# A change to a kernel

A Trainium2 kernel in raw Bass. Each change is traced through the code before it is run; then its result is given, and at the end why.

## The kernel

This version passes the check below. Parts that the changes do not touch are left out, as marked.

~~~python
from contextlib import ExitStack
import concourse.bass as bass
from concourse import mybir
F32 = mybir.dt.float32
F32R = mybir.dt.float32r
I32 = mybir.dt.int32
U32 = mybir.dt.uint32
U8 = mybir.dt.uint8
ACT = mybir.ActivationFunctionType
ALU = mybir.AluOpType
AX_X = mybir.AxisListType.X
P = 128
EPS = 1e-5
MASKED = -1000000000.0
NEG_HUGE = -3.0e38
def at(i, n=1):
    return bass.ds(i, n)
def wait(eng, sem, value):
    if isinstance(value, int) and value <= 0:
        return
    eng.wait_ge(sem, value)
def decoder_kernel(nc, io, dims):
    B, S, D, S2, DI, NST, TAPS, E, HF = dims
    KD = D // P
    KI = DI // P
    T = S // P
    G = B * T
    KC = -(-S2 // P)
    S2_LAST = S2 - (KC - 1) * P
    CH = -(-S2 // 4)
    CHUNKS = [(c * CH, min(S2, (c + 1) * CH)) for c in range(4)]
    KH = -(-HF // P)
    H_LAST = HF - (KH - 1) * P
    HH = HF // 2
    NT = (2 * B * S + E * (P - 1)) // P
    ffn_sorted = nc.dram_tensor("ffn_sorted", [NT * P, D], F32).ap()
    xn3_dram = nc.dram_tensor("xn3_dram", [G * P, D], F32).ap()
    b_dram = nc.dram_tensor("b_dram", [B, NST * S], F32).ap()
    top = ExitStack()
    with top:
        def sem(name):
            return top.enter_context(nc.semaphore(name))
        def buf(ctx, name, shape, dt=F32):
            return ctx.enter_context(nc.sbuf_tensor(name, shape, dt))
# ... lines 45 to 49 left out
STEADY = {
# ... lines 51 to 68 left out
FILL = {
# ... lines 70 to 76 left out
FIRST = {
# ... lines 78 to 83 left out
LAST = {
# ... lines 85 to 98 left out
DRAIN = {
# ... lines 100 to 111 left out
def mixer_phase(nc, io, dims, env, sem, buf):
    B, S, D, S2, DI, NST, TAPS, E, HF = dims
    KD, KI, T, KC = env["KD"], env["KI"], env["T"], env["KC"]
# ... lines 115 to 117 left out
    STEPS = KI * NST
    NPT = -(-KC // 4)
    NAV = -(-KC // 2)
    NB = 4
    HS = 8
    DS = 2
    QCH = len(CHUNKS)
    with ExitStack() as ctx:
        def sb(name, shape, dt=F32):
            return buf(ctx, name, shape, dt)
        def ps(name):
            return ctx.enter_context(nc.psum_tensor(name, [P, 512], F32))
# ... lines 130 to 179 left out
        CONV_BANKS = (pm[1], pm[0], pm[1], pm[0])
        RES_BANKS = (pm[1], pm[0], pm[1], pm[0])
        DT_BANKS = (pm[1], pm[0], pm[0], pm[0])
        xn_m = sim[:, 1, 0:T * D].rearrange("p (t d) -> p t d", t=T)
        XN = (xn_m, xn, xn)
# ... lines 185 to 198 left out
        LN = [{k: sem(f"ln{i}_{k}") for k in ("stat", "mv", "var", "log", "r0", "newton", "xn", "tr", "xT")}
              for i in range(3)]
        XNT = (xnT_m, xnT_a, xnT_a)
        LN_BANKS = (pm, pa, pa)
        def rows(b, t):
            return x_all[:, b * T + t, :]
        def of_row(t, b, j):
            return t[:, (b % 2) * KI + j, :]
        def ln_statistics(dve, i, b):
            s, (stat, mv, var, log, r, tmp) = LN[i], ln_buf[i]
            for t in range(T):
                nc.vector.bn_stats(stat[:, t, :], rows(b, t)).then_inc(s["stat"], 1)
            dve.wait_ge(s["stat"], b * T + T)
            for t in range(T):
                nc.vector.bn_aggr(mv[:, t, :], stat[:, t, :]).then_inc(s["mv"], 1)
            dve.wait_ge(s["mv"], b * T + T)
            nc.vector.tensor_scalar(var[:], mv[:, :, 1], EPS, None, ALU.add).then_inc(s["var"], 1)
        def ln_root(act, i, b):
            s, (stat, mv, var, log, r, tmp) = LN[i], ln_buf[i]
            act.wait_ge(s["var"], b + 1)
            nc.scalar.activation(log[:], var[:], ACT.Ln).then_inc(s["log"], 1)
            act.wait_ge(s["log"], b + 1)
            nc.scalar.activation(r[:], log[:], ACT.Exp, scale=-0.5).then_inc(s["r0"], 1)
# ... lines 222 to 235 left out
        def ln_transpose(pe, i, b, k):
            for t in range(T):
                pe.wait_ge(LN[i]["xn"], b * T + t + 1)
                last = nc.tensor.transpose(LN_BANKS[i][k][:, t * P:(t + 1) * P], XN[i][:, t, k * P:(k + 1) * P], ident[:])
            last.then_inc(LN[i]["tr"], 1)
        def ln_evacuate(act, i, b):
            for k in range(KD):
                act.wait_ge(LN[i]["tr"], b * KD + k + 1)
                nc.scalar.copy(XNT[i][:, k, :], LN_BANKS[i][k][:]).then_inc(LN[i]["xT"], 1)
        with nc.Block() as block:
            @block.sync
            def _(sp):
# ... lines 248 to 265 left out
                def context(b):
                    wait(sp, av_mm, b * T)
                    wait(sp, s_mm, b * QCH * T)
                    wait(sp, ctx_ld, b * 48)
                    full = (KC - 1) * P
                    sp.dma_start(ctx_t[:], io["ctxT"][b].rearrange("(k p) s -> p k s", p=P)).then_inc(ctx_ld, 16)
                    sp.dma_start(ctx_n[:, 0:KC - 1, :], io["ctx"][b, 0:full, :].rearrange(
                        "(c p) d -> p c d", p=P)).then_inc(ctx_ld, 16)
                    sp.dma_start(ctx_n[0:S2_LAST, KC - 1, :], io["ctx"][b, full:S2, :]).then_inc(ctx_ld, 16)
                def load_mask(b, q):
                    wait(sp, pick_ok, b * QCH * T + QCH * (q - 1))
                    wait(sp, mask_ld, 16 * (b * T + q))
                    sp.dma_start(mask[:, q % 2, 0:S2], io["mask"][b, q * P:(q + 1) * P, :]).then_inc(mask_ld, 16)
                def store_b(b):
                    sp.wait_ge(b_ev, b + 1)
                    sp.dma_start(b_dram[b].rearrange("(n s) -> n s", n=NST), b_row).then_inc(b_st, 16)
                def load_b(b, c):
                    sp.wait_ge(b_st, 16 * (b + 1))
                    n = NST // NB
                    wait(sp, u_ok, b * STEPS - NST + n * (c + 1))
                    wait(sp, b_ld, 16 * (b * NB + c))
                    sp.dma_start(b_all[:, c * n:(c + 1) * n, :], b_dram[at(b), c * n * S:(c + 1) * n * S].to_broadcast(
                        (P, n * S)).rearrange("p (n s) -> p n s", n=n)).then_inc(b_ld, 16)
                def store_tokens(b):
                    for t in range(T):
                        sp.wait_ge(LN[2]["xn"], b * T + t + 1)
                        sp.dma_start(xn3_dram[at(b * S + t * P, P), :], xn[:, t, :]).then_inc(tok_st, 16)
                store_b(0)
                for c in range(NB):
# ... lines 295 to 321 left out
            def _(pool):
# ... lines 323 to 336 left out
                def times_x(b, j):
                    pool.wait_ge(dt_ok, b * KI + j + 1)
                    wait(pool, yg_ok, b * KI + j - 1)
                    nc.gpsimd.tensor_tensor(dtx[:, j % 2, :], dt_[:, j % 2, :], of_row(xs, b, j), ALU.mult).then_inc(dtx_ok, 1)
                def body(b, scan, inp, att_, when):
                    a, m = b - 1, b + 1
                    for i in range(STEPS):
                        j, n = divmod(i, NST)
                        if scan:
                            if j == 0 and n % (NST // NB) == 0:
                                pool.wait_ge(b_ld, 16 * (b * NB + n // (NST // NB) + 1))
                            if n == 0:
                                pool.wait_ge(dtx_ok, b * KI + j + 1)
                            wait(pool, scan_ok, b * STEPS + i - 1)
                            nc.gpsimd.tensor_tensor(u[:, i % 2, :], dtx[:, j % 2, :], b_all[:, n, :],
                                                    ALU.mult).then_inc(u_ok, 1)
# ... lines 353 to 381 left out
            def _(act):
                def exp_and_ln():
                    nc.scalar.preload_act_table_set("natural_log_exp_and_others")
                exp_and_ln()
                def softplus(b, j):
                    act.wait_ge(dt_mm, b * KI + j + 1)
                    wait(act, dt_ok, b * KI + j)
                    if j == 0:
                        act.wait_ge(b_st, 16 * (b + 1))
                    z, e, n = DT_BANKS[j], dt_[:, j % 2, :], 3 * (b * KI + j)
                    nc.scalar.activation(e, z[:], ACT.Abs, bias=b_dt[:, j:j + 1]).then_inc(sp_step, 1)
                    nc.scalar.activation(sp_pos[:], z[:], ACT.Relu, bias=b_dt[:, j:j + 1]).then_inc(pos_ok, 1)
                    act.wait_ge(sp_step, n + 1)
                    nc.scalar.activation(e, e, ACT.Exp, scale=-1.0).then_inc(sp_step, 1)
                    act.wait_ge(sp_step, n + 2)
                    nc.scalar.activation(e, e, ACT.Ln, bias=1.0).then_inc(sp_step, 1)
                def copy_sums(b, j):
                    act.wait_ge(sum_ok, b * STEPS + NST * (j + 1))
                    nc.scalar.copy(dtx[:, j % 2, :], ysum[:]).then_inc(yT_ok, 1)
                def silus(m):
                    act.wait_ge(conv_step, (TAPS - 1) * (m * KI + KI))
                    for j in range(KI):
                        nc.scalar.activation(of_row(xs, m, j), of_row(xs, m, j), ACT.Silu).then_inc(silu_ok, 1)
                    act.wait_ge(res_ev, m * KI + KI)
                    for j in range(KI):
                        nc.scalar.activation(of_row(gate, m, j), of_row(gate, m, j), ACT.Silu).then_inc(res_ok, 1)
                    exp_and_ln()
                def body(b, scan, inp, att_, when):
                    a, m = b - 1, b + 1
                    exp_and_ln()
                    for i in range(STEPS):
                        j, n = divmod(i, NST)
                        if scan:
                            if i == 0 and not att_:
                                act.wait_ge(a_ok, 1)
                            if n == 0:
                                act.wait_ge(dt_ok, b * KI + j + 1)
                            wait(act, scan_ok, b * STEPS + i - DS + 1)
                            nc.scalar.activation(da[i % DS][:], dt_[:, j % 2, :], ACT.Exp,
                                                 scale=a_neg[:, j, n:n + 1]).then_inc(da_ok, 1)
# ... lines 422 to 504 left out
            def _(dve):
                def set_up_biases():
                    dve.wait_ge(ones_ok, 1)
                    dve.wait_ge(wa_ld, 16 * 9)
                    for k in range(KD):
                        nc.vector.tensor_scalar(bk_b[:, k, :], ones, b_qkv[:, 1, k:k + 1], None, ALU.mult).then_inc(bias_b, 1)
                        nc.vector.tensor_scalar(bv_b[:, k, :], ones, b_qkv[:, 2, k:k + 1], None, ALU.mult).then_inc(bias_b, 1)
                def set_up_products():
                    dve.wait_ge(setup_mm, 1)
                    flat = "p k d -> p (k d)"
                    nc.vector.tensor_copy(w_qk[:].rearrange(flat), pa[0][:, 0:KD * D]).then_inc(setup_ok, 1)
                    nc.vector.tensor_copy(w_vo[:].rearrange(flat), pa[1][:, 0:KD * D]).then_inc(setup_ok, 1)
                    nc.vector.tensor_copy(c_vo[:], pv[:, 0:D]).then_inc(setup_ok, 1)
                    nc.vector.tensor_copy(wq_bk[:], pv[:, D:D + KD]).then_inc(setup_ok, 1)
                    nc.vector.tensor_copy(bq_k[:], pv[:, D + KD:D + 2 * KD]).then_inc(setup_ok, 1)
                    nc.vector.tensor_scalar(neg_c0[:], pv[:, D + 2 * KD:D + 2 * KD + 1], -1.0, MASKED, ALU.mult,
                                            ALU.add).then_inc(setup_ok, 1)
                    dve.wait_ge(setup_ok, 6)
                def convolve(m, j):
                    x_ps, n = CONV_BANKS[j], (TAPS - 1) * (m * KI + j)
                    if isinstance(m, int) and m == 0:
                        dve.wait_ge(wi_ld, 48)
                    dve.wait_ge(tap_ok, m * KI + j + 1)
                    for s in range(1, TAPS):
                        if s > 1:
                            dve.wait_ge(conv_step, n + s - 1)
                        tail = of_row(xs, m, j)[:, s:S]
                        nc.vector.scalar_tensor_tensor(
                            out=tail, in0=x_ps[:, 0:S - s], scalar=w_conv[:, j, TAPS - 1 - s:TAPS - s],
                            in1=tail, op0=ALU.mult, op1=ALU.add).then_inc(conv_step, 1)
                def add_softplus(b, j):
                    dve.wait_ge(pos_ok, b * KI + j + 1)
                    dve.wait_ge(sp_step, 3 * (b * KI + j + 1))
                    nc.vector.tensor_tensor(dt_[:, j % 2, :], sp_pos[:], dt_[:, j % 2, :], ALU.add).then_inc(dt_ok, 1)
                def read_out(b, j):
                    dve.wait_ge(back_mm, b * KI + j + 1)
                    nc.vector.scalar_tensor_tensor(out=dtx[:, j % 2, :], in0=of_row(xs, b, j), scalar=d_skip[:, j:j + 1],
                                                   in1=ysum[:], op0=ALU.mult, op1=ALU.add).then_inc(y_ok, 1)
                    dve.wait_ge(y_ok, b * KI + j + 1)
                    if isinstance(b, int) and b == 0 and j == 0:
                        dve.wait_ge(res_st, 16)
                        dve.wait_ge(res_st, 16)
                    dve.wait_ge(res_ok, b * KI + j + 1)
                    nc.vector.tensor_tensor(yg[:, j, :], dtx[:, j % 2, :], of_row(gate, b, j), ALU.mult).then_inc(yg_ok, 1)
                def pick(a, q, c):
                    lo, hi = CHUNKS[c]
                    if c == 0:
                        dve.wait_ge(inv_ok, a * T + q + 1)
                    dve.wait_ge(s_mm, a * QCH * T + QCH * q + c + 1)
                    nc.vector.copy_predicated(sim[:, q % 2, lo:hi], mask[:, q % 2, lo:hi], pa[c % 2][:, 0:hi - lo]).then_inc(pick_ok, 1)
                def maximum(a, q):
                    dve.wait_ge(pick_ok, a * QCH * T + QCH * (q + 1))
                    nc.vector.reduce_max(row_max[:, q:q + 1], sim[:, q % 2, :], AX_X).then_inc(max_ok, 1)
                    dve.wait_ge(max_ok, a * T + q + 1)
                    nc.vector.tensor_scalar(row_max[:, q:q + 1], row_max[:, q:q + 1], -1.0, None,
                                            ALU.mult).then_inc(nmax_ok, 1)
                def body(b, scan, inp, att_, when):
                    a, m = b - 1, b + 1
                    for i in range(STEPS):
                        j, n = divmod(i, NST)
                        if scan:
                            dve.wait_ge(da_ok, b * STEPS + i + 1)
                            dve.wait_ge(u_ok, b * STEPS + i + 1)
                            wait(dve, sum_ok, b * STEPS + i - HS + 1)
                            if not att_ and i == HS - 4:
                                set_up_products()
# ... lines 571 to 606 left out
                        if att_:
# ... lines 608 to 610 left out
                            if i == when["ln_a_norm"]:
                                wait(dve, tok_st, 16 * T * a)
                                ln_normalise(dve, 1, a)
                            if i == when["row_const"]:
# ... lines 615 to 648 left out
            def _(pe):
# ... lines 650 to 670 left out
                def keep_warm(count, bank):
                    for _ in range(count):
                        nc.tensor.transpose(bank[:, 0:P], ident[:], ident[:])
                def project_in(m, j, k, bank, done):
                    last = nc.tensor.matmul(bank[:], w_in[:, k, j * P:(j + 1) * P], xnT_m[:, k, :],
                                            start=k == 0, stop=k == KD - 1)
                    if k == KD - 1:
                        last.then_inc(done, 1)
                def project_dt(b, j, k):
                    last = nc.tensor.matmul(DT_BANKS[j][:], w_dt[:, k, j * P:(j + 1) * P], of_row(xs, b, k),
                                            start=k == 0, stop=k == KI - 1)
                    if k == KI - 1:
                        last.then_inc(dt_mm, 1)
                def sum_state(b, i):
                    if i % NST == 0:
                        wait(pe, y_ok, b * KI + i // NST)
                    pe.wait_ge(scan_ok, b * STEPS + i + 1)
                    n = i % NST
                    for t in range(T):
                        last = nc.tensor.matmul(ysum[:, t * P:(t + 1) * P], h[:, i % HS, t * P:(t + 1) * P], ident[:],
                                                is_transpose=True, start=n == 0 and t == 0, stop=n == NST - 1 and t == T - 1)
                    last.then_inc(sum_ok, 1)
                def turn_sums(b, j):
                    pe.wait_ge(yT_ok, b * KI + j + 1)
                    for t in range(T):
                        last = nc.tensor.transpose(ysum[:, t * P:(t + 1) * P], dtx[:, j % 2, t * P:(t + 1) * P], ident[:])
                    last.then_inc(back_mm, 1)
                def sum_states(b, i, scan, att_, when):
                    def summed(n):
                        return max(0, min(2 * (n - when["y_turn"] - 1), n))
# ... lines 701 to 712 left out
                def mamba_in(b, i, scan, att_, when):
# ... lines 714 to 723 left out
                    for j in range(KI):
                        for k in range(KD):
                            if i == when["in_proj"][j][k]:
# ... lines 727 to 730 left out
                                elif j == 1 and k == 0 and scan:
                                    pe.wait_ge(pos_ok, b * KI + 2)
                                elif j >= 2 and k == 0:
                                    pe.wait_ge(conv_step, (TAPS - 1) * (m * KI + j - 1))
                                project_in(m, j, k, CONV_BANKS[j], ip_mm)
                    for j in range(KI):
                        for k in range(KD):
                            if i == when["res_proj"][j][k]:
                                if k == 0 and j == 0:
                                    pe.wait_ge(conv_step, (TAPS - 1) * (m * KI + 3))
                                elif k == 0 and j == 1 and scan:
                                    pe.wait_ge(pos_ok, b * KI + 3)
                                elif k == 0 and j == 1:
                                    pe.wait_ge(conv_step, (TAPS - 1) * (m * KI + 4))
                                elif k == 0:
                                    pe.wait_ge(res_ev, m * KI + j - 1)
                                project_in(m, KI + j, k, RES_BANKS[j], res_mm)
# ... lines 748 to 765 left out
                def mamba_rest(b, i, inp, att_, when):
                    for k in range(KI):
                        if i == when["dt_proj"][1][k]:
                            if k == 0 and inp:
                                pe.wait_ge(LN[0]["xT"], (b + 1) * KD + 1)
                            elif k == 0:
                                pe.wait_ge(pos_ok, b * KI)
                            project_dt(b, 1, k)
                        if i == when["dt_proj"][2][k]:
                            if k == 0 and inp:
                                pe.wait_ge(conv_step, (TAPS - 1) * ((b + 1) * KI + 4))
                            elif k == 0:
                                pe.wait_ge(pos_ok, b * KI + 2)
                            project_dt(b, 2, k)
                        if i == when["dt_proj"][3][k]:
                            if k == 0 and inp:
                                pe.wait_ge(res_ev, (b + 1) * KI + 4)
                            elif k == 0:
                                pe.wait_ge(pos_ok, b * KI + 3)
                            project_dt(b, 3, k)
                def attention(a, i, scan, inp, when):
                    b = a + 1
                    for t in range(T):
                        if i == when["out_proj"][t]:
                            if t == 0:
                                pe.wait_ge(yg_ok, a * KI + KI)
                                wait(pe, LN[2]["xT"], a * KD)
                            for j in range(KI):
                                last = nc.tensor.matmul(pa[t // 2][:, t % 2 * D:t % 2 * D + D], yg[:, j, t * P:(t + 1) * P],
# ... lines 795 to 801 left out
                    if i == when["query_const"]:
                        pe.wait_ge(LN[1]["xT"], a * KD + KD)
                        wait(pe, r_ok, a)
                        for t in range(T):
                            for k in range(KD):
# ... lines 807 to 816 left out
                    for q in range(T):
                        for c in range(QCH):
                            if i == when["score"][q][c]:
                                lo, hi = CHUNKS[c]
                                if q == 0 and c == 0:
                                    pe.wait_ge(q_ok, a * KD + KD)
                                    pe.wait_ge(ctx_ld, 48 * (a + 1))
                                if c >= 2:
                                    pe.wait_ge(pick_ok, QCH * (a * T + q) + c - 1)
                                elif q == 1:
                                    pe.wait_ge(pick_ok, QCH * a * T + c + 3)
                                elif q >= 2:
                                    pe.wait_ge(pt_ok, NPT * (a * T + q - 2) + c + 3)
                                for k in range(KD):
                                    last = nc.tensor.matmul(pa[c % 2][:, 0:hi - lo], xnT_a[:, k, q * P:(q + 1) * P],
                                                            ctx_t[:, k, lo:hi], start=k == 0, stop=k == KD - 1)
                                last.then_inc(s_mm, 1)
                        for g in range(NPT):
                            if i == when["p_turn"][q][g]:
                                if g == 0:
                                    pe.wait_ge(exp_ok, a * T + q + 1)
                                if g >= 2:
                                    pe.wait_ge(pt_ok, NPT * (a * T + q) + g - 1)
                                elif q < T - 1:
                                    pe.wait_ge(pick_ok, QCH * (a * T + q + 1) + g + 3)
                                else:
                                    pe.wait_ge(pt_ok, NPT * (a * T + q - 1) + g + 3)
                                for c in range(4 * g, min(4 * g + 4, KC)):
                                    w = P if c < KC - 1 else S2_LAST
                                    last = nc.tensor.transpose(pa[g % 2][0:w, (c - 4 * g) * P:(c - 4 * g + 1) * P],
                                                               sim[:, q % 2, c * P:c * P + w], ident[:])
                                last.then_inc(pt_mm, 1)
                        for g in range(NAV):
                            if i == when["av"][q][g]:
                                if q > 0 and g == 0:
                                    pe.wait_ge(x2_ok, a * T + q)
                                elif g == 0:
                                    pe.wait_ge(c_ok, a + 1)
                                pe.wait_ge(pt_ok, NPT * (a * T + q) + g // 2 + 1)
                                for c in range(2 * g, min(2 * g + 2, KC)):
                                    w = P if c < KC - 1 else S2_LAST
                                    for k in range(KD):
                                        last = nc.tensor.matmul(pv[:, k * P:(k + 1) * P], ctx_n[0:w, c, k * P:(k + 1) * P],
# ... lines 860 to 883 left out
                def body(b, scan, inp, att_, when):
                    for i in range(STEPS):
                        if not scan and not att_ and i == 0:
                            pe.wait_ge(id_ok, 1)
                        keep_warm(when["warm"].get(i, 0), pm[1] if att_ else da[0])
                        if scan or att_ and i < NST:
                            sum_states(b, i, scan, att_, when)
                        if att_:
                            attention(b - 1, i, scan, inp, when)
                        if scan:
                            mamba_rest(b, i, inp, att_, when)
                        if inp:
                            mamba_in(b, i, scan, att_, when)
                body(-1, False, True, False, FILL)
                body(0, True, True, False, FIRST)
                for b in range(1, B - 1):
                    body(b, True, True, True, STEADY)
                body(B - 1, True, False, True, LAST)
                body(B, False, False, True, DRAIN)
def routed_ffn_phase(nc, io, dims, env, sem, buf):
    B, S, D, S2, DI, NST, TAPS, E, HF = dims
    KD, G, KH, H_LAST, HH, NT = (env[k] for k in ("KD", "G", "KH", "H_LAST", "HH", "NT"))
    x_all, ident, scores = env["x_all"], env["ident"], env["scores"]
    ffn_sorted, xn3_dram = env["ffn_sorted"], env["xn3_dram"]
    NGU = KD * HF
    NW = 2 * NGU + KH * D
    PARTS = ((0, 2 * NGU), (2 * NGU, NW))
    COLS = NT + NT % 2
    LOOP = NT + 2
    WLD = 16 * 5
    with ExitStack() as ctx:
        def sb(name, shape, dt=F32):
            return buf(ctx, name, shape, dt)
        w_raw = sb("w_raw", [P, 2, NW])
        w_hi = sb("w_hi", [P, 2 * NW], F32R)
        w_lo = sb("w_lo", [P, 2 * NW], F32R)
        tok_in = sb("tok_in", [P, 2, D])
        tok = sb("tok", [P, NT, D])
        tokT_hi = sb("tokT_hi", [P, 2, KD * P], F32R)
        tokT_lo = sb("tokT_lo", [P, 2, KD * P], F32R)
        act_ = sb("act_", [P, HF])
        hid = sb("hid", [P, 2, KH * P])
        hidT_hi = sb("hidT_hi", [P, KH, P], F32R)
        hidT_lo = sb("hidT_lo", [P, KH, P], F32R)
        y_sb = sb("y_sb", [P, 2, D])
        tri = sb("tri", [P, P])
        ones = sb("ones2", [P, P])
        iot = sb("iot", [P, P], I32)
        iot_f = sb("iot_f", [P, P])
        num = sb("num", [P, G], I32)
        num_f = sb("num_f", [P, G])
# ... lines 935 to 940 left out
        w_top = sb("w_top", [P, 2, G])
        first = sb("first", [P, 2, G])
        w_low = sb("w_low", [P, 2, G])
        w_part = sb("w_part", [P, 2, G])
# ... lines 945 to 948 left out
        both = sb("both", [P, G, E])
# ... lines 950 to 963 left out
        y_two = tok[:, 0:G, :]
        place_row = w_lo[:, NW:NW + 2 * G * P].rearrange("p (k g m) -> p k g m", k=2, g=G)
        place_tile = w_lo[:, 0:2 * G * COLS].rearrange("p (k g t) -> p k g t", k=2, g=G)
        hot_tile = tok[:].rearrange("p i d -> p (i d)")[:, 0:2 * G * COLS].rearrange("p (k g t) -> p k g t", k=2, g=G)
        tile_end = sb("tile_end", [1, E + 4], I32)
        silu_scrap = sb("silu_scrap", [P, 1])
        pool_scrap2 = sb("pool_scrap2", [P, 16])
        def ps(name, n=512):
            return ctx.enter_context(nc.psum_tensor(name, [P, n], F32))
        ps_g = [ps("ps_g0"), ps("ps_g1")]
        ps_u = [ps("ps_u0"), ps("ps_u1")]
        ps_x, ps_h0, ps_h1, ps_y = ps("ps_x"), ps("ps_h0"), ps("ps_h1"), ps("ps_y")
        iota_ok, tri_zero, tri_ok, one_ok = (sem(n) for n in ("iota_ok", "tri_zero", "tri_ok", "one_ok"))
        step, mask_ok, rank_mm, pos_ok2, tab_ok = (sem(n) for n in ("step", "mask_ok", "rank_mm", "pos_ok2", "tab_ok"))
        tile_hot, row_hot, id_mm, id_ok = (sem(n) for n in ("tile_hot", "row_hot", "id_mm", "tok_id_ok"))
        out_st = sem("out_st")
        first_ld, wts_ld = ([sem(f"{n}{p}") for p in range(2)] for n in ("first_ld", "wts_ld"))
        hi_ok, w_ok = sem("hi_ok"), sem("w_ok")
        tile_ld, y_st = ([sem(f"{n}{p}") for p in range(2)] for n in ("tile_ld", "y_st"))
        PAIRS = 4
        tok_ld = [sem(f"tok_ld{n}") for n in range(PAIRS)]
        AHEAD = 4
        def so_far(i, p):
            return i * 8 + 16 - 8 * p
        x_mm, xT_hi, xT_lo, gu_mm, silu2_ok, hid_ok, h_mm, hT_hi, hT_lo, y_mm, y_ok2 = (
            sem(n) for n in ("x_mm", "xT_hi", "xT_lo", "gu_mm", "silu2_ok", "hid_ok", "h_mm", "hT_hi", "hT_lo", "y_mm",
                             "y_ok2"))
        low_ld, up_ld, comb = sem("low_ld"), [sem(f"up_ld{g}") for g in range(G // 2)], sem("comb")
        low_in = sem("low_in")
        def load_expert(eng, e, p, done):
            w, full, last = w_raw[:, p, :], (KH - 1) * P, NW - D
            for n, src in enumerate((io["w1T"], io["w2T"])):
                eng.dma_start(w[:, n * NGU:(n + 1) * NGU].rearrange("p (k h) -> p k h", k=KD),
                              src[at(e)].rearrange("a (k p) h -> p (a k) h", p=P)).then_inc(done, 16)
            eng.dma_start(w[:, 2 * NGU:last].rearrange("p (c d) -> p c d", d=D),
                          io["w3T"][at(e), 0:full, :].rearrange("a (c p) d -> p (a c) d", p=P)).then_inc(done, 16)
            for half in range(2):
                eng.dma_start(w[half * H_LAST:(half + 1) * H_LAST, last:NW],
                              io["w3T"][at(e), full:HF, :].rearrange("a p d -> p (a d)")).then_inc(done, 16)
        def gathered(i):
            return 32 * (i // (2 * PAIRS) + 1) - (16 if i == NT - 1 and NT % 2 else 0)
        def reload(eng, e, p, done):
            eng.wait_ge(w_ok, 2 * e + 2)
            load_expert(eng, e + 2, p, done)
        with nc.Block() as block:
            @block.sync
            def _(sp):
                load_expert(sp, 0, 0, first_ld[0])
                load_expert(sp, 1, 1, first_ld[1])
                def load(i, q):
                    come = gathered(i) if isinstance(i, int) else (i - q) * (16 // PAIRS) + 32
                    sp.wait_ge(tok_ld[q // 2], come)
                    sp.dma_start(tok_in[:, q % 2, :], tok[:, at(i), :].rearrange("p a d -> p (a d)")
                                 ).then_inc(tile_ld[q % 2], 16)
                def store(i, p):
                    sp.wait_ge(y_ok2, i + 1)
                    sp.dma_start(ffn_sorted[at(i * P, P), :], y_sb[:, p, :]).then_inc(y_st[p], 16)
                for e in range(2):
                    reload(sp, e, e, first_ld[e])
                def store_and_load(i, q):
                    store(i, q % 2)
                    load(i + AHEAD, (q + AHEAD) % GROUP)
                GROUP = 2 * PAIRS
                LAST = (NT - AHEAD) // GROUP * GROUP
# ... lines 1028 to 1040 left out
            def _(pool):
# ... lines 1042 to 1051 left out
                def split(e, p):
                    for n, (lo, hi) in enumerate(PARTS):
                        nc.gpsimd.tensor_copy(w_hi[:, p * NW + lo:p * NW + hi], w_raw[:, p, lo:hi]).then_inc(hi_ok, 1)
                        pool.wait_ge(hi_ok, 2 * e + n + 1)
                        take_wait()
                        nc.gpsimd.tensor_tensor(w_lo[:, p * NW + lo:p * NW + hi], w_raw[:, p, lo:hi],
                                                w_hi[:, p * NW + lo:p * NW + hi].bitcast(F32), ALU.subtract).then_inc(w_ok, 1)
                taken = [0]
                def take_wait():
                    k = taken[0] % 16
                    nc.gpsimd.tensor_tensor(pool_scrap2[:, k:k + 1], ident[:, 0:1], ident[:, 0:1], ALU.mult)
                    taken[0] += 1
                def next_expert(e, p, loaded, count):
                    last_tile = pool.value_load(tile_end[0:1, at(e - 2)], min_val=1, max_val=NT)
                    pool.wait_ge(y_mm, last_tile)
                    take_wait()
                    pool.wait_ge(loaded, count)
                    take_wait()
                    split(e, p)
# ... lines 1071 to 1084 left out
                        reload(pool, 2 * j + p, p, wts_ld[p])
                for p in range(2):
                    next_expert(E - 2 + p, p, wts_ld[p], WLD * (E // 2 - 2))
                def fetch(y, k, done):
                    for g in range(G):
                        pool.indirect_dma_start(y[:, g, :], None, ffn_sorted,
                                                bass.IndirectOffsetOnAxis(ap=pos[:, k, g:g + 1], axis=0)).then_inc(done(g), 16)
                def stored(n):
                    for p in range(2):
                        stores = pool.value_load(tile_end[0:1, E + 2 * p + n:E + 2 * p + n + 1], min_val=1, max_val=NT)
                        pool.wait_ge(y_st[p], stores * 16)
                        take_wait()
                pool.wait_ge(pos_ok2, 1)
                stored(0)
                fetch(y_one, 0, lambda g: low_ld)
                stored(1)
                fetch(y_two, 1, lambda g: up_ld[g // 2])
            @block.scalar
            def _(act):
                def round_tokens(i, p):
                    act.wait_ge(x_mm, i + 1)
                    wait(act, gu_mm, 2 * (i - 1))
                    nc.scalar.copy(tokT_hi[:, p, :], ps_x[:, 0:KD * P]).then_inc(xT_hi, 1)
                def silu(i):
                    for c in range(2):
                        act.wait_ge(gu_mm, 2 * i + c + 1)
                        wait(act, hid_ok, 2 * (i - 1) + c + 1)
                        nc.scalar.activation(act_[:, c * HH:(c + 1) * HH], ps_g[c][:, 0:HH], ACT.Silu).then_inc(silu2_ok, 1)
                def round_hidden(i):
                    act.wait_ge(h_mm, 2 * i + 2)
                    wait(act, y_mm, i)
                    nc.scalar.copy(hidT_hi[:, 0:4, :], ps_h0[:].rearrange("p (c m) -> p c m", c=4)).then_inc(hT_hi, 1)
                    nc.scalar.copy(hidT_hi[:, 4:KH, :], ps_h1[:, 0:(KH - 4) * P].rearrange("p (c m) -> p c m", m=P)
                                   ).then_inc(hT_hi, 1)
                for p in range(2):
                    act.wait_ge(first_ld[p], WLD)
                    for lo, hi in PARTS:
                        nc.scalar.copy(w_hi[:, p * NW + lo:p * NW + hi], w_raw[:, p, lo:hi]).then_inc(hi_ok, 1)
                nc.scalar.activation(silu_scrap[:], ident[:, 0:1], ACT.Silu)
                round_tokens(0, 0)
                round_tokens(1, 1)
                silu(0)
                def pair(i):
                    for k in range(2):
                        round_hidden(i + k - 1)
                        round_tokens(i + k + 1, k)
                        silu(i + k)
                pair(1)
                with act.Fori(3, NT - 2, 2) as i:
                    pair(i)
                round_hidden(NT - 3)
                round_tokens(NT - 1, 0)
# ... lines 1137 to 1141 left out
            def _(dve):
                count = [0]
                def chain(ins):
                    ins.then_inc(step, 1)
                    count[0] += 1
                    dve.wait_ge(step, count[0])
                def over_e(t):
                    return t.unsqueeze(2).to_broadcast([P, G, E])
                def over_g(t):
                    return t.unsqueeze(1).to_broadcast([P, G, E])
# ... lines 1152 to 1169 left out
                dve.wait_ge(one_ok, 3)
                chain(nc.vector.tensor_copy(tot[:], ps_u[0][:, 0:G * E].rearrange("p (g e) -> p e g", e=E)))
                flat = "p e g -> p (e g)"
                chain(nc.vector.tensor_tensor_scan(inc[:].rearrange(flat), seg[:].rearrange(flat), tot[:].rearrange(flat),
                                                   0.0, ALU.mult, ALU.add))
                chain(nc.vector.tensor_tensor(tot[:], inc[:], tot[:], ALU.subtract))
                chain(nc.vector.tensor_tensor(slot[:], ps_g[0][:, 0:G * E].rearrange("p (g e) -> p g e", e=E),
                                              tot[:].rearrange("p e g -> p g e"), ALU.add))
                chain(nc.vector.tensor_copy(cnt_f[:], inc[:, :, G - 1]))
# ... lines 1179 to 1186 left out
                for k in range(2):
                    chain(nc.vector.tensor_tensor(eq[:], oh[:, k, :, :], slot[:], ALU.mult))
                    chain(nc.vector.reduce_sum(pos_f[:, k, :], eq[:], AX_X))
                chain(nc.vector.tensor_tensor(first[:, 0, :], pos_f[:, 0, :], pos_f[:, 1, :], ALU.is_lt))
                chain(nc.vector.tensor_scalar(first[:, 1, :], first[:, 0, :], -1.0, 1.0, ALU.mult, ALU.add))
                chain(nc.vector.tensor_tensor(w_part[:, 0, :], pos_f[:, 0, :], pos_f[:, 1, :], ALU.min))
                chain(nc.vector.tensor_tensor(pos_f[:, 1, :], pos_f[:, 0, :], pos_f[:, 1, :], ALU.max))
# ... lines 1194 to 1204 left out
                    nc.vector.tensor_tensor(place_tile[:, k, :, :], hot_tile[:, k],
                                            num_f[:].unsqueeze(2).to_broadcast(hot), ALU.mult).then_inc(tile_hot, 1)
                    for g in range(0, G, G // 2):
                        hot_r = [P, G // 2, P]
                        nc.vector.tensor_tensor(place_row[:, k, g:g + G // 2, :], iot_f[:].unsqueeze(1).to_broadcast(hot_r),
                                                r_f[:, k, g:g + G // 2].unsqueeze(2).to_broadcast(hot_r), ALU.is_equal
                                                ).then_inc(row_hot, 1)
                for k in range(2):
                    chain(nc.vector.tensor_tensor(w_part[:, 0, :], w_top[:, 0, :], first[:, k, :], ALU.mult))
                    chain(nc.vector.tensor_tensor(w_part[:, 1, :], w_top[:, 1, :], first[:, 1 - k, :], ALU.mult))
                    chain(nc.vector.tensor_tensor(w_low[:, k, :], w_part[:, 0, :], w_part[:, 1, :], ALU.add))
                dve.wait_ge(id_mm, 1)
                nc.vector.tensor_copy(tok_id[:], ps_y[:, 0:NT]).then_inc(id_ok, 1)
                shape = [1, LOOP, E]
                chain(nc.vector.tensor_tensor(ge[:], tile_id[:].unsqueeze(2).to_broadcast(shape),
                                              tend[0:1, :].unsqueeze(1).to_broadcast(shape), ALU.is_ge))
                chain(nc.vector.reduce_sum(tile_e[:], ge[:], AX_X))
                chain(nc.vector.tensor_scalar(tile_e[:], tile_e[:], float(E - 1), None, ALU.min))
                chain(nc.vector.tensor_copy(tile_end[:, 0:E], tend[0:1, :]))
                chain(nc.vector.tensor_scalar(tile_end[:, E:E + 2], tend[0:1, E - 2:E], 1.0, None, ALU.add))
                chain(nc.vector.tensor_copy(tile_end[:, E + 2:E + 4], tend[0:1, E - 2:E]))
                chain(nc.vector.tensor_scalar(tile_end[:, E:E + 4], tile_end[:, E:E + 4], 1, None, ALU.arith_shift_right))
                nc.vector.tensor_copy(tile_expert[:], tile_e[:]).then_inc(tab_ok, 1)
                def multiply(i, p):
                    for c in range(2):
                        dve.wait_ge(silu2_ok, 2 * i + c + 1)
                        wait(dve, h_mm, 2 * (i - 1))
                        if c == 1:
                            nc.vector.tensor_tensor(hid[:, p, HF:KH * P], act_[:, HF - H_LAST:HF],
                                                    ps_u[c][:, HH - H_LAST:HH], ALU.mult)
                        nc.vector.tensor_tensor(hid[:, p, c * HH:(c + 1) * HH], act_[:, c * HH:(c + 1) * HH],
                                                ps_u[c][:, 0:HH], ALU.mult).then_inc(hid_ok, 1)
                def rest_of_tokens(i, p):
                    dve.wait_ge(xT_hi, i + 1)
                    wait(dve, gu_mm, 2 * (i - 1))
                    nc.vector.tensor_tensor(tokT_lo[:, p, :], ps_x[:, 0:KD * P], tokT_hi[:, p, :].bitcast(F32),
                                            ALU.subtract).then_inc(xT_lo, 1)
                def rest_of_hidden(i):
                    wait(dve, y_mm, i)
                    dve.wait_ge(hT_hi, 2 * i + 1)
                    for c, n, bank in ((0, 4, ps_h0), (4, KH - 5, ps_h1)):
                        if c:
                            dve.wait_ge(hT_hi, 2 * i + 2)
                        nc.vector.tensor_tensor(hidT_lo[:, c:c + n, :], bank[:, 0:n * P].rearrange("p (c m) -> p c m", m=P),
                                                hidT_hi[:, c:c + n, :].bitcast(F32), ALU.subtract).then_inc(hT_lo, 1)
                    low_half = hidT_hi[H_LAST:P, KH - 1, :]
                    nc.vector.tensor_tensor(low_half, ps_h1[H_LAST:P, (KH - 5) * P:(KH - 4) * P], low_half.bitcast(F32),
                                            ALU.subtract).then_inc(hT_lo, 1)
                def evacuate(i, p):
                    dve.wait_ge(y_mm, i + 1)
                    wait(dve, y_st[p], so_far(i - 2, p))
                    nc.vector.tensor_copy(y_sb[:, p, :], ps_y[:, 0:D]).then_inc(y_ok2, 1)
                def split_rest(e):
                    for n, (lo, hi) in enumerate(PARTS):
                        dve.wait_ge(hi_ok, 2 * e + n + 1)
                        nc.vector.tensor_tensor(w_lo[:, e * NW + lo:e * NW + hi], w_raw[:, e, lo:hi],
                                                w_hi[:, e * NW + lo:e * NW + hi].bitcast(F32), ALU.subtract).then_inc(w_ok, 1)
                split_rest(0)
                rest_of_tokens(0, 0)
# ... lines 1264 to 1266 left out
                def pair(i):
                    for k in range(2):
                        rest_of_hidden(i + k - 1)
                        rest_of_tokens(i + k + 1, k)
                        multiply(i + k, 1 - k)
                        evacuate(i + k - 1, k)
                def add_lower(first, last):
                    dve.wait_ge(low_ld, 16 * G)
                    for g in range(first, last):
                        nc.vector.scalar_tensor_tensor(out=x_all[:, g, :], in0=y_one[:, g, :], scalar=w_low[:, 0, g:g + 1],
                                                       in1=x_all[:, g, :], op0=ALU.mult, op1=ALU.add).then_inc(low_in, 1)
# ... lines 1278 to 1300 left out
            def _(pe):
                def keep_warm(count):
                    for _ in range(count):
                        nc.tensor.transpose(ps_g[1][:, 0:P], ident[:], ident[:])
                keep_warm(36)
                pe.wait_ge(mask_ok, 1)
                pe.wait_ge(tri_ok, 1)
                pe.wait_ge(one_ok, 3)
                flat = "p g e -> p (g e)"
                nc.tensor.matmul(ps_g[0][:, 0:G * E], tri[:], both[:].rearrange(flat), start=True, stop=True)
                nc.tensor.matmul(ps_u[0][:, 0:G * E], ones[:], both[:].rearrange(flat), start=True, stop=True).then_inc(rank_mm, 1)
                keep_warm(55)
                for k in range(2):
                    pe.wait_ge(tile_hot, k + 1)
                    for g in range(G):
                        if g % (G // 2) == 0:
                            pe.wait_ge(row_hot, 2 * k + g // (G // 2) + 1)
                        last = nc.tensor.matmul(ps_y[:, 0:COLS], place_row[:, k, g, :], place_tile[:, k, g, :],
                                                start=k == 0 and g == 0, stop=k == 1 and g == G - 1)
                last.then_inc(id_mm, 1)
                keep_warm(28)
                pe.wait_ge(tab_ok, 1)
                def expert(i):
                    return pe.value_load(tile_expert[0:1, at(i)], min_val=0, max_val=E - 1)
                def transpose_tokens(i, p):
                    if isinstance(i, int) and i < AHEAD:
                        pe.wait_ge(tok_ld[i // 2 % PAIRS], gathered(i))
                        x = tok[:, i, :]
                    else:
                        pe.wait_ge(tile_ld[p], so_far(i - AHEAD, p))
                        x = tok_in[:, p, :]
                    wait(pe, xT_lo, i)
                    for k in range(KD):
                        last = nc.tensor.transpose(ps_x[:, k * P:(k + 1) * P], x[:, k * P:(k + 1) * P], ident[:])
                    last.then_inc(x_mm, 1)
                def gate_up(i, p, e):
                    pe.wait_ge(w_ok, 2 * e + 1)
                    pe.wait_ge(xT_lo, i + 1)
                    parts = ((tokT_hi, w_hi), (tokT_hi, w_lo), (tokT_lo, w_hi))
                    for c in range(2):
                        wait(pe, hid_ok, 2 * (i - 1) + c + 1)
                        for out, first in ((ps_g[c], c * HH), (ps_u[c], NGU + c * HH)):
                            for k in range(KD):
                                for n, (x, w) in enumerate(parts):
                                    last = nc.tensor.matmul(out[:, 0:HH], x[:, p, k * P:(k + 1) * P],
                                                            w[:, at(e % 2 * NW + (first + k * HF), HH)],
                                                            start=k == 0 and n == 0, stop=k == KD - 1 and n == 2)
                        last.then_inc(gu_mm, 1)
                def transpose_hidden(i, p):
                    pe.wait_ge(hid_ok, 2 * i + 2)
                    wait(pe, hT_lo, 3 * i)
                    for c in range(4):
                        last = nc.tensor.transpose(ps_h0[:, c * P:(c + 1) * P], hid[:, p, c * P:(c + 1) * P], ident[:])
                    last.then_inc(h_mm, 1)
                    for c in range(4, KH):
                        last = nc.tensor.transpose(ps_h1[:, (c - 4) * P:(c - 3) * P], hid[:, p, c * P:(c + 1) * P], ident[:])
                    last.then_inc(h_mm, 1)
                def down(i):
                    e = expert(i)
                    pe.wait_ge(w_ok, 2 * e + 2)
                    wait(pe, y_ok2, i)
                    pe.wait_ge(hT_lo, 3 * i + 3)
                    parts = ((hidT_hi, w_hi), (hidT_hi, w_lo), (hidT_lo, w_hi))
                    for c in range(KH):
                        for n, (x, w) in enumerate(parts if c < KH - 1 else parts[0:2]):
                            last = nc.tensor.matmul(ps_y[:, 0:D], x[:, c, :],
                                                    w[:, at(e % 2 * NW + (2 * NGU + c * D), D)],
                                                    start=c == 0 and n == 0, stop=c == KH - 1 and n == 1)
                    last.then_inc(y_mm, 1)
                transpose_tokens(0, 0)
                transpose_tokens(1, 1)
                gate_up(0, 0, expert(0))
                def pair(i):
                    for k in range(2):
                        e = expert(i + k)
                        transpose_hidden(i + k - 1, k)
                        transpose_tokens(i + k + 1, k)
                        gate_up(i + k, 1 - k, e)
                        down(i + k - 1)
# ... lines 1380 to 1391 left out
def kernel(x, ctx_1024, mask_BxSxS2_bk1, L0_attn_W_in, L0_attn_W_conv, L0_attn_b_conv, L0_attn_W_x, L0_attn_W_dt,
# ... lines 1393 to 1397 left out
    def lay(a, *axes):
        a = np.asarray(a)
        return np.ascontiguousarray(a.transpose(axes) if axes else a)
    def columns(a):
        return lay(np.asarray(a).reshape(-1, P), 1, 0)
    B, S, D = x.shape
    S2 = ctx_1024.shape[1]
    DI, NST = L0_attn_A_log.shape
    TAPS = L0_attn_W_conv.shape[2]
    E, HF, _ = L0_ffn_W1.shape
# ... lines 1408 to 1430 left out
    io = {k: nc.dram_tensor(f"in_{k}", a.shape, mybir.dt.from_np(a.dtype), kind="ExternalInput").ap()
          for k, a in arrays.items()}
    io["out"] = nc.dram_tensor("out", [B * S, D], F32, kind="ExternalOutput").ap()
    decoder_kernel(nc, io, (B, S, D, S2, DI, NST, TAPS, E, HF))
    result = run_bass_kernel_spmd(nc, [{f"in_{k}": a for k, a in arrays.items()}], core_ids=[0])
    return result.results[0]["out"].reshape(B, S, D)
~~~

## The check

Each version is built for the chip and then run in the instruction-level simulator with its race detector on. The run must end, and the outputs must be finite and agree with the reference within bounds. A version can fail by a data race, a semaphore race, a deadlock, NaN or inf, wrong values, a read of memory that it has not written, or a refusal by the build. The simulator fills memory that was never written with NaN and refuses most reads of bytes that still belong to an earlier tile. The race detector takes semaphore waits and drains, with what follows from them, as order. Queue order serves between TensorE's matmuls and transposes, except in the row-tile case below; on another engine it does not order a compute instruction's write after an earlier compute instruction's read, whatever the distance. It also counts as data races, when nothing orders them, two engines on one PSUM bank and 32-partition quadrant, reads included; two matmuls from different row tiles of one tiling mode into one bank and quadrant; and two Pool instructions in which different Q7 cores both read or both write the same 16 partitions, the cores being counted from each operand's start partition. A wait on an engine's compute instruction covers its earlier compute instructions. Most reads of SBUF or PSUM bytes last written under another tensor's name are refused, padding included.

## Change 1, to the kernel above

~~~diff
--- before.py
+++ after.py
@@ -907,6 +907,8 @@
     ffn_sorted, xn3_dram = env["ffn_sorted"], env["xn3_dram"]
     NGU = KD * HF
     NW = 2 * NGU + KH * D
+    COLS_GU = ((0, 512), (512, 1024), (1024, 2 * HF))
+    UP1 = 1024 - HF
     PARTS = ((0, 2 * NGU), (2 * NGU, NW))
     COLS = NT + NT % 2
     LOOP = NT + 2
@@ -990,10 +992,11 @@
                              "y_ok2"))
         low_ld, up_ld, comb = sem("low_ld"), [sem(f"up_ld{g}") for g in range(G // 2)], sem("comb")
         low_in = sem("low_in")
+        g_mm = sem("g_mm")
         def load_expert(eng, e, p, done):
             w, full, last = w_raw[:, p, :], (KH - 1) * P, NW - D
             for n, src in enumerate((io["w1T"], io["w2T"])):
-                eng.dma_start(w[:, n * NGU:(n + 1) * NGU].rearrange("p (k h) -> p k h", k=KD),
+                eng.dma_start(w[:, 0:2 * NGU].rearrange("p (k h) -> p k h", k=KD)[:, :, n * HF:(n + 1) * HF],
                               src[at(e)].rearrange("a (k p) h -> p (a k) h", p=P)).then_inc(done, 16)
             eng.dma_start(w[:, 2 * NGU:last].rearrange("p (c d) -> p c d", d=D),
                           io["w3T"][at(e), 0:full, :].rearrange("a (c p) d -> p (a c) d", p=P)).then_inc(done, 16)
@@ -1106,10 +1109,11 @@
                     wait(act, gu_mm, 2 * (i - 1))
                     nc.scalar.copy(tokT_hi[:, p, :], ps_x[:, 0:KD * P]).then_inc(xT_hi, 1)
                 def silu(i):
-                    for c in range(2):
-                        act.wait_ge(gu_mm, 2 * i + c + 1)
-                        wait(act, hid_ok, 2 * (i - 1) + c + 1)
-                        nc.scalar.activation(act_[:, c * HH:(c + 1) * HH], ps_g[c][:, 0:HH], ACT.Silu).then_inc(silu2_ok, 1)
+                    act.wait_ge(g_mm, i + 1)
+                    wait(act, hid_ok, 2 * i)
+                    nc.scalar.activation(act_[:, 0:512], ps_g[0][:], ACT.Silu).then_inc(silu2_ok, 1)
+                    act.wait_ge(gu_mm, 2 * i + 1)
+                    nc.scalar.activation(act_[:, 512:HF], ps_g[1][:, 0:HF - 512], ACT.Silu).then_inc(silu2_ok, 1)
                 def round_hidden(i):
                     act.wait_ge(h_mm, 2 * i + 2)
                     wait(act, y_mm, i)
@@ -1226,14 +1230,16 @@
                 chain(nc.vector.tensor_scalar(tile_end[:, E:E + 4], tile_end[:, E:E + 4], 1, None, ALU.arith_shift_right))
                 nc.vector.tensor_copy(tile_expert[:], tile_e[:]).then_inc(tab_ok, 1)
                 def multiply(i, p):
-                    for c in range(2):
-                        dve.wait_ge(silu2_ok, 2 * i + c + 1)
-                        wait(dve, h_mm, 2 * (i - 1))
-                        if c == 1:
-                            nc.vector.tensor_tensor(hid[:, p, HF:KH * P], act_[:, HF - H_LAST:HF],
-                                                    ps_u[c][:, HH - H_LAST:HH], ALU.mult)
-                        nc.vector.tensor_tensor(hid[:, p, c * HH:(c + 1) * HH], act_[:, c * HH:(c + 1) * HH],
-                                                ps_u[c][:, 0:HH], ALU.mult).then_inc(hid_ok, 1)
+                    dve.wait_ge(silu2_ok, 2 * i + 1)
+                    dve.wait_ge(gu_mm, 2 * i + 1)
+                    wait(dve, h_mm, 2 * (i - 1))
+                    nc.vector.tensor_tensor(hid[:, p, 0:UP1], act_[:, 0:UP1], ps_g[1][:, HF - 512:512], ALU.mult).then_inc(hid_ok, 1)
+                    dve.wait_ge(silu2_ok, 2 * i + 2)
+                    dve.wait_ge(gu_mm, 2 * i + 2)
+                    nc.vector.tensor_tensor(hid[:, p, HF:KH * P], act_[:, HF - H_LAST:HF],
+                                            ps_u[0][:, HF - UP1 - H_LAST:HF - UP1], ALU.mult)
+                    nc.vector.tensor_tensor(hid[:, p, UP1:HF], act_[:, UP1:HF], ps_u[0][:, 0:HF - UP1],
+                                            ALU.mult).then_inc(hid_ok, 1)
                 def rest_of_tokens(i, p):
                     dve.wait_ge(xT_hi, i + 1)
                     wait(dve, gu_mm, 2 * (i - 1))
@@ -1337,15 +1343,21 @@
                     pe.wait_ge(w_ok, 2 * e + 1)
                     pe.wait_ge(xT_lo, i + 1)
                     parts = ((tokT_hi, w_hi), (tokT_hi, w_lo), (tokT_lo, w_hi))
-                    for c in range(2):
-                        wait(pe, hid_ok, 2 * (i - 1) + c + 1)
-                        for out, first in ((ps_g[c], c * HH), (ps_u[c], NGU + c * HH)):
-                            for k in range(KD):
-                                for n, (x, w) in enumerate(parts):
-                                    last = nc.tensor.matmul(out[:, 0:HH], x[:, p, k * P:(k + 1) * P],
-                                                            w[:, at(e % 2 * NW + (first + k * HF), HH)],
-                                                            start=k == 0 and n == 0, stop=k == KD - 1 and n == 2)
-                        last.then_inc(gu_mm, 1)
+                    for c, out in enumerate((ps_g[0], ps_g[1], ps_u[0])):
+                        lo, hi = COLS_GU[c]
+                        if c == 0:
+                            wait(pe, silu2_ok, 2 * (i - 1) + 1)
+                        elif c == 1:
+                            wait(pe, silu2_ok, 2 * i)
+                            wait(pe, hid_ok, 2 * (i - 1) + 1)
+                        else:
+                            wait(pe, hid_ok, 2 * i)
+                        for k in range(KD):
+                            for n, (x, w) in enumerate(parts):
+                                last = nc.tensor.matmul(out[:, 0:hi - lo], x[:, p, k * P:(k + 1) * P],
+                                                        w[:, at(e % 2 * NW + (k * 2 * HF + lo), hi - lo)],
+                                                        start=k == 0 and n == 0, stop=k == KD - 1 and n == 2)
+                        last.then_inc(gu_mm if c else g_mm, 1)
                 def transpose_hidden(i, p):
                     pe.wait_ge(hid_ok, 2 * i + 2)
                     wait(pe, hT_lo, 3 * i)
~~~

### Trace

**Step 1. Hunks in order.**
- H1 adds `COLS_GU = ((0, 512), (512, 1024), (1024, 2 * HF))` and `UP1 = 1024 - HF`, used as column splits.
- H2 adds semaphore `g_mm`.
- H3 changes `load_expert`: the w1T and w2T loads now interleave per k in `w_raw[:, p, 0:2*NGU]`.
- H4 changes `silu`: it reads `ps_g[0]` whole, then `ps_g[1][:, 0:HF-512]`, waits on `g_mm`, `hid_ok` and `gu_mm`, and increments `silu2_ok` twice.
- H5 changes `multiply`: it reads `act_`, `ps_g[1]` and `ps_u[0]`, writes `hid`, and increments `hid_ok` twice.
- H6 changes `gate_up`: three output banks `ps_g[0]`, `ps_g[1]`, `ps_u[0]`, with new waits and `g_mm`/`gu_mm` increments.

**Step 2. Sizes.** HF is not printed, but it is bounded by the code. The write `hid[:, p, HF:KH * P]` takes H_LAST columns, so P - H_LAST = H_LAST and H_LAST = 64. `KH - 5` is a count above 0, so KH >= 6. The third range must fit one bank: 2*HF - 1024 <= 512, so HF <= 768. KH = 6 gives HF = 704, the value that fits both. Then UP1 = 320, 2*HF = 1408, and the banks hold 512, 512 and 384 columns. The Trainium skill's PSUM page limits one matmul output to one 2 KiB bank, and 512 fp32 exactly fills it, so all three shapes are legal.

**Step 3. H3 layout against H6.** With `2*NGU` = KD*1408 viewed as `(k h)`, row k is at k*1408. Gate goes to columns 0..703 and up to 704..1407. H6 reads at `k * 2 * HF + lo` = k*1408 + 0, 512 or 1024. The two loads write disjoint bytes and together cover 0..2*NGU. Source and destination shapes are both [P, KD, 704]. `PARTS` still cuts at 2*NGU, so `w_ok >= 2e+1` covers the whole gate/up area. The w3T area is untouched. The layout agrees.

**Step 4. H5 values.** Bank `ps_g[0]` holds gate 0..511. `ps_g[1]` holds gate 512..703 at 0..191 and up 0..319 at 192..511. `ps_u[0]` holds up 320..703 at 0..383.
- `ps_g[1][:, HF - 512:512]` is 192:512, 320 wide, and matches `act_[:, 0:320]`.
- `ps_u[0][:, 0:384]` matches `act_[:, 320:704]`.
- The duplicate reads `ps_u[0][:, 320:384]` = up 640..703 against `act_[:, 640:704]`, and writes hid 704..767.

Each is correct. Each VectorE instruction has one PSUM input and one SBUF input.

**Step 5. PE waits against readers of the previous tile.** Are the banks free when rewritten?
- i=0: `2*(i-1)+1` = -1, `2*i` = 0 and -1 all skip. Earlier VectorE reads of `ps_g[0]` and `ps_u[0]` precede `tab_ok`, which PE awaits.
- i=1: c=0 needs `silu2_ok >= 1`, the read of `ps_g[0]` by silu(0). c=1 needs `silu2_ok >= 2` and `hid_ok >= 1`, both readers of `ps_g[1]`. c=2 needs `hid_ok >= 2`, the reader of `ps_u[0]`.
- i=5: 9; 10 and 9; 10. The last tile NT-1: 2NT-3; 2NT-2 and 2NT-3; 2NT-2.

PE writes never meet readers of tile i-1. Each bank carries one accumulation group with its own `start`, so no group clears another's bits.

**Step 6. Counts.** `last.then_inc(gu_mm if c else g_mm, 1)` gives `g_mm` one and `gu_mm` two per tile. The final `gu_mm` for tile i-2 is 2(i-1), and it follows the last use of the token buffers. Thus `wait(act, gu_mm, 2 * (i - 1))` in `round_tokens` and its twin in `rest_of_tokens` still protect `tokT_hi` and `tokT_lo`. `silu2_ok` and `hid_ok` stay at two per tile, each incremented by one engine.

**Step 7. act_ and hid.** silu(i) waits `hid_ok >= 2i`, so both multiplies of i-1 have finished reading `act_`. The first multiply needs `silu2_ok >= 2i+1` and reads act_ 0..319, inside the first activation's 0..511. The second needs `2i+2` before it reads 320..703. `h_mm >= 2(i-1)` covers both transposes of the old `hid` slot. The duplicate write carries no increment, but the following VectorE write does, and a wait on that covers the earlier one.

**Step 8. Same-tile readers of `ps_g[1]`.** Here one bank now has two reading engines. Are those reads ordered?
ACT: `act.wait_ge(gu_mm, 2 * i + 1)`, then the activation reads `ps_g[1][:, 0:192]`, all 128 partitions, and posts `silu2_ok` = 2i+2.
DVE: `dve.wait_ge(silu2_ok, 2 * i + 1)`, `dve.wait_ge(gu_mm, 2 * i + 1)`, `wait(dve, h_mm, 2 * (i - 1))`, then the product reads `ps_g[1][:, 192:512]`, all 128 partitions, and posts `hid_ok` = 2i+1.

At i=0 ACT waits `gu_mm >= 1`, while DVE waits `silu2_ok >= 1` and `gu_mm >= 1`. `silu2_ok` = 1 comes from the first activation, on `ps_g[0]`, not from the one on `ps_g[1]`. DVE's wait on `silu2_ok >= 2` comes only after this product. ACT's only `hid_ok` wait in `silu(0)` is for 0, which skips. So neither read follows the other.
At i=5 ACT has `hid_ok >= 10` and `gu_mm >= 11`; DVE has `silu2_ok >= 11`, `gu_mm >= 11` and `h_mm >= 8`. Ordering would need `silu2_ok >= 12` on DVE or `hid_ok >= 11` on ACT, and neither is present. The last tile has the same form.

**Step 9. Does disjointness of columns close it?** The Trainium skill's PSUM page states that ScalarE-read with VectorE-read on one bank and quadrant raises `PSUM_COLLISION`, disjoint columns included. The check counts reads too. Could a chain through PE order them? `gu_mm` = 2i+1 releases both at once; the `gu_mm >= 2i+2` wait on DVE is after the product, and PE's c=2 group needs only `hid_ok >= 2i`. No chain exists. In the old code ACT read `ps_g[c]` and DVE read `ps_u[c]`, distinct banks. This is a data race.

**Step 10. Remaining places.** `ps_u[0]` is read by DVE only and `ps_g[0]` by ACT only during a tile. Deadlock: gate_up(i) needs only silu(i-1) and multiply(i-1), which need gate_up(i-1); `transpose_hidden(i-1)` already waits `hid_ok >= 2i`. No cycle appears. Some tail lines of the engine streams are left out and are not judged.

**Step 11. Weighing.** Layout, values, counts and progress hold. The one fault is the unordered pair of reads of bank `ps_g[1]` by ScalarE and VectorE, present from tile 0 and in every tile. The forecast is that the race detector reports it as a PSUM bank conflict before any output comparison.

Verdict before the run: it fails with a data race (chance of passing: 4 in 100).

### Result

The version failed with a data race.

~~~text
PsumBankConflict: PSUM bank conflict (core 0): Activation READ(ps_g1) and the earlier DVE READ(ps_g1) both use PSUM bank 1, partitions 0-31, and nothing orders them: the earlier instruction is DVE instruction #792 and engine Activation is only synchronized with DVE instructions through #790.
Prior Instruction I-8242 : DVE TensorTensor wait:S[gu_mm]>=1 out=[dt.float32@hid_set:[[1536, 128], [1, 320]]] in=[dt.float32@act__set:[[704, 128], [1, 320]], dt.float32@ps_g1_set+192:[[512, 128], [1, 320]]] op=AluOpType.mult  update:S[hid_ok]++1
Current Instruction I-7998 : ACT Activation wait:S[gu_mm]>=1 out=[dt.float32@act__set+512:[[704, 128], [1, 192]]] in=[dt.float32@ps_g1_set:[[512, 128], [1, 192]], 0, 1, 0] func=ActivationFunctionType.Silu  update:S[silu2_ok]++1
Prior Instruction Traceback:
  File
~~~

## Trying a fix

Steps 8 and 9 found this fault. DVE I-8242, the `hid[:, p, 0:UP1]` product on columns 192 to 511, and Activation I-7998, the silu on columns 0 to 191, both read `ps_g1` at tile 0. Each waits on `gu_mm` >= 1, which releases both and orders neither.

~~~diff
--- before.py
+++ after.py
@@ -1231,5 +1231,5 @@
                 nc.vector.tensor_copy(tile_expert[:], tile_e[:]).then_inc(tab_ok, 1)
                 def multiply(i, p):
-                    dve.wait_ge(silu2_ok, 2 * i + 1)
+                    dve.wait_ge(silu2_ok, 2 * i + 2)
                     dve.wait_ge(gu_mm, 2 * i + 1)
                     wait(dve, h_mm, 2 * (i - 1))
~~~

The count 2i + 2 is posted by the activation that reads `ps_g[1]`, so the product now follows it in every tile. That activation needs only `gu_mm` >= 2i + 1 and earlier products, so no cycle arises. PE still waits for both readers before it rewrites the bank. No semaphore total changes. The remaining risk is a later fault, hidden because the run stopped at tile 0, perhaps in the tail lines left out. Chance of passing: 90 in 100.

The patched version passed the check.

The pass confirms that one raised count orders the two reads and that no fault hidden behind the first fails the check; the patched version was not run on a chip. The patch cures the fault, giving up the overlap, which the bank forbids, and the freedom of the product to go before the activation. "That activation needs only `gu_mm` >= 2i + 1 and earlier products" is too narrow: its stream also waits `x_mm`, `h_mm` and `y_mm`. An alternative, not run here, is `hid_ok` >= 2i + 1 before the second activation in `silu`.

## Why change 1 failed

The deciding rule is in the Trainium skill's PSUM page and in the message: two engines on one bank and quadrant must be ordered, reads and disjoint columns included. Before the change, separate banks `ps_g[c]` and `ps_u[c]` protected these lines. The same page measured wrong data and `PSUM_COLLISION` on trn2 for overlapping reads, so a run on a chip could raise that error and read wrong data whenever the two overlap.

The trace in hindsight. The forecast was right. Step 8 decided it by comparing the two engines' waits on `ps_g[1]`, and step 9 closed the escape through disjoint columns.

Step 10 is false where it says "gate_up(i) needs only silu(i-1) and multiply(i-1)": it also waits `w_ok` for `2 * e + 1` and `xT_lo` for `i + 1`. Step 10 left the tails of the engine streams unjudged because they are left out. The patched version, which keeps the new layout, counts and `g_mm`, settles for the check that these complete with right values.

To carry over. When matmul outputs are repacked so that one PSUM bank holds columns for both ScalarE and VectorE, check that, where both use one quadrant of that bank, a wait, direct or through a chain of waits, puts one engine's access after the other's; a shared wait on the matmul orders neither.
